# A change to a kernel

A Trainium2 kernel in raw Bass. Each change is traced through the code before it is run; then its result is given, and at the end why.

## The inputs

From the reference program:

~~~python
kernel_name = 'mk_prb_d1_jaxref_r8_56cd9b'
~~~

The reference program's inputs, by name, type and shape:

~~~text
L0_attn_query: float32 [16, 512, 128]
L0_attn_W_qkv: float32 [384, 128]
L0_attn_b_qkv: float32 [384]
L0_attn_W_out: float32 [128, 128]
L0_attn_b_out: float32 [128]
L0_attn_quantum_weights: float32 [4, 8, 8]
L0_attn_photonic_phases: float32 [16, 128]
L0_attn_entanglement_gates: float32 [3, 8, 4]
L0_attn_superposition_logits: float32 [4]
L0_ffn_Wg: float32 [128, 8]
L0_ffn_W1: float32 [8, 128, 512]
L0_ffn_b1: float32 [8, 512]
L0_ffn_W2: float32 [8, 512, 128]
L0_ffn_b2: float32 [8, 128]
~~~

## The kernel

This version passes the check below. Parts that the changes do not touch are left out, as marked.

~~~python
import math
from contextlib import ExitStack
import concourse.bass as bass
from concourse import mybir
ALU = mybir.AluOpType
ACT = mybir.ActivationFunctionType
F32 = mybir.dt.float32
BF16 = mybir.dt.bfloat16
I32 = mybir.dt.int32
U32 = mybir.dt.uint32
AX_X = mybir.AxisListType.X
P = 128
T = 4
BT = P * T
C = 128
NH = 8
HD = C // NH
NT = NH - 1
NC = 4
DEPTH = 3
E = 8
HID = 512
# ... lines 23 to 29 stand in the diff
PI_HI = 6.28125
PI_MID = 0.0019350051879882812
# ... lines 32 to 34 left out
GROUP = 4
GT = GROUP * T
TILES = 2 * GROUP * BT // P + E - 1
# ... lines 38 to 44 left out
OWN_UNITS = [u for u in UNITS if u not in POOL_UNITS]
PE_UNITS = [("weighted", 0), ("weighted", 1), ("weighted", 5)]
ABS_PARTS = [part for t in range(T)
# ... lines 48 to 50 left out
XS = 2
XN = 6
YS = 6
WS = 3
FS = 4
GS = 2
class Signal:
    def __init__(self, sem, per):
        self.sem, self.per = sem, per
    def value(self, k, n=None):
        return k * self.per + (self.per if n is None else n)
class Landing:
    def __init__(self, sems, dmas=1):
        self.sems, self.dmas = sems, dmas
    def of(self, k):
        return self.sems[k % len(self.sems)]
    def value(self, k):
        return (k // len(self.sems) + 1) * 16 * self.dmas
def bc_mid(ap, n):
    return ap.unsqueeze(1).to_broadcast([ap.shape[0], n, ap.shape[1]])
def bc_last(ap, n):
    return ap.unsqueeze(2).to_broadcast([ap.shape[0], ap.shape[1], n])
def build(nc, query, W_qkv, b_qkv, W_out, b_out, quantum_weights, photonic_phases, entanglement_gates,
          superposition_logits, Wg, W1, b1, W2, b2, out):
    B, S, _ = query.shape
    NB = B * S // BT
# ... lines 77 to 79 left out
    w_cat = nc.dram_tensor("w_cat", [E, P, WCOLS], F32, kind="Internal").ap()
    rows_in = [nc.dram_tensor(f"rows_in_{n}", [ROWS, C], F32, kind="Internal").ap() for n in range(GS)]
    rows_out = [nc.dram_tensor(f"rows_out_{n}", [ROWS, C], F32, kind="Internal").ap() for n in range(GS)]
# ... lines 83 to 89 stand in the diff
        g, r = b // GROUP, b % GROUP
        combine_step[b] = max(min(GROUP * g + 3 + (r + 1) // 2, NB), GROUP + r // 2, b + 1)
    combined_at = {}
    for b in range(NB):
        combined_at.setdefault(combine_step[b], []).append(b)
    combine_order = [b for k in sorted(combined_at) for b in combined_at[k]]
    with ExitStack() as ctx:
        def sb(name, shape, dtype=F32):
            return ctx.enter_context(nc.sbuf_tensor(name, shape, dtype))
        def psum(name, shape):
            return ctx.enter_context(nc.psum_tensor(name, shape, F32))
        def sem(name):
            return ctx.enter_context(nc.semaphore(name))
        def signal(name, per=1):
            return Signal(sem(name), per)
# ... lines 105 to 129 left out
        a_plus = sb("a_plus", [P, DEPTH * NT])
        a_minus = sb("a_minus", [P, DEPTH * NT])
# ... lines 132 to 152 left out
        vsum = sb("vsum", [P, T, HD])
        f_tmp = sb("f_tmp", [P, 3, T, HD])
# ... lines 155 to 178 stand in the diff
        pr = sb("pr", [P, 3, T, NH * NH])
        power = pr[:, 0]
# ... lines 181 to 201 left out
        tile_expert = sb("tile_expert", [1, GS, TILES], I32)
# ... lines 203 to 209 left out
        wqkv_rows = hid.rearrange("p a c n -> p (a c n)")[:, 0:QKV].rearrange("p (r c) -> p r c", r=3)
        wout_rows = hid.rearrange("p a c n -> p (a c n)")[:, QKV:QKV + C]
        b1_rows = turned[0:E * HC, 0, 0, :]
        b_in = got[0:96, 0].rearrange("p k t c -> p (k t c)")[:, 0:QKV]
        b_rest = got[0:96, 0].rearrange("p k t c -> p (k t c)")[:, 512:512 + QKV]
        ps_h = psum("ps_h", [P, 2, HC, P])
        ps_r = psum("ps_r", [P, 2, 512])
# ... lines 217 to 222 left out
        weights_in = sem("weights_in")
        params_in = sem("params_in")
        bias_in = sem("bias_in")
# ... lines 226 to 239 left out
        entangle_consts = sem("entangle_consts")
# ... lines 241 to 256 left out
        scores_ready = signal("scores_ready")
# ... lines 258 to 269 left out
        z0_ready = signal("z0_ready", 2)
        d0_ready = signal("d0_ready", 4)
# ... lines 272 to 279 stand in the diff
        k_psum = signal("k_psum", T)
        q_psum = signal("q_psum", T)
        kq_copied = signal("kq_copied", T)
        own_prod = signal("own_prod", len(OWN_UNITS))
# ... lines 284 to 317 left out
        hidden_ready = signal("hidden_ready", HC)
        added_step = signal("added_step", 2 * T)
# ... lines 320 to 328 stand in the diff
            at, n = ANGLES[name]
            return table[:, at:at + n]
# ... lines 331 to 365 left out
        def mat(name):
            return mats[:, MATS.index(name), :]
# ... lines 368 to 374 left out
        def _(sp):
            def load_x(k):
                if k >= XS:
                    sp.wait_ge(xn_ready.sem, xn_ready.value(k - XS))
                src = x_dram[k * BT:(k + 1) * BT, :].rearrange("(t p) c -> p t c", p=P)
                sp.dma_start(x_sb[:, k % XS], src).then_inc(x_loaded.of(k), 16)
            def load_base(k):
                if k >= YS:
                    sp.wait_ge(stored.of(k), stored.value(k - YS))
                src = x_dram[k * BT:(k + 1) * BT, :].rearrange("(t p) c -> p t c", p=P)
                sp.dma_start(yacc[:, k % YS], src).then_inc(base_loaded.of(k), 16)
            def store(k):
                sp.wait_ge(added_step.sem, added_step.value(combine_order.index(k)))
                dst = out_dram[k * BT:(k + 1) * BT, :].rearrange("(t p) c -> p t c", p=P)
                sp.dma_start(dst, yacc[:, k % YS]).then_inc(stored.of(k), 16)
            def load_tile(n):
                g, s = n // TILES, n % TILES
                if s == 0:
# ... lines 393 to 401 stand in the diff
                if s == 0:
                    sp.wait_ge(scattered[g], 16 * 2 * GT)
                sp.dma_start(x_tile[:, n % WS, :], rows_in[g % GS][rows_at(n), :]).then_inc(rows_landed.of(n), 16)
            def store_tile(n):
                sp.wait_ge(turn_copied.sem, turn_copied.value(y_turn(n)))
# ... lines 407 to 415 stand in the diff
            sp.dma_start(prow[:, 0:16], diag.unsqueeze(0), allow_slow_non_contiguous=True).then_inc(params_in, 16)
            sp.dma_start(prow[:, 16:112], entanglement_gates.rearrange("a b c -> (a b c)").unsqueeze(0)).then_inc(params_in, 16)
            sp.dma_start(prow[:, 112:116], quantum_weights[:, 0, 0].unsqueeze(0), allow_slow_non_contiguous=True).then_inc(params_in, 16)
            sp.dma_start(prow[:, 116:120], superposition_logits.unsqueeze(0)).then_inc(params_in, 16)
            sp.dma_start(b1_rows, b1.rearrange("e (c p) -> (e c) p", p=P)).then_inc(small_in, 16)
            sp.dma_start(b_out_row[:], b_out.unsqueeze(0)).then_inc(small_in, 16)
            load_x(XS)
            sp.wait_ge(zeroed, 1)
            for rows in rows_in:
                dst = rows.rearrange("(p a n) c -> p a (n c)", p=P, a=3)
                sp.dma_start(dst, zeros.unsqueeze(1).to_broadcast([P, 3, ROWS // 3])).then_inc(rows_cleared, 16)
            sp.dma_start(w_cat[:, :, 0:HID], W1).then_inc(cat_made, 16)
            for c in range(HC):
                sp.dma_start(w_cat[:, :, HID + c * C:HID + (c + 1) * C],
                             W2[:, c * P:(c + 1) * P, :]).then_inc(cat_made, 16)
# ... lines 431 to 443 stand in the diff
                    s = n % TILES
                    if s == 0:
# ... lines 446 to 450 left out
            for b in combined_at.get(NB, []):
                store(b)
            for b in range(NB - YS, NB):
                sp.wait_ge(stored.of(b), stored.value(b))
# ... lines 455 to 461 stand in the diff
            last.then_inc(setup_psum, 1)
            pe.wait_ge(params_in, 64)
# ... lines 464 to 466 left out
            nc.tensor.transpose(ps_q[:, 0:E * HC], b1_rows, ident[0:E * HC, 0:E * HC]).then_inc(setup_psum, 1)
            pe.wait_ge(ones_made, 2)
            nc.tensor.matmul(ps_f[:, 0, :], ones[:], below_diag[:], start=True, stop=True).then_inc(setup_psum, 1)
            def tile_turn(n, sig):
                pe.wait_ge(rows_landed.of(n), rows_landed.value(n))
# ... lines 472 to 476 left out
            def tile_up(n):
# ... lines 478 to 481 left out
                for c in range(HC):
                    last = nc.tensor.matmul(ps_h[:, n % 2, c, :], w_tile[:, n % WS, c * P:(c + 1) * P],
# ... lines 484 to 492 left out
            def tiles(k, first, last):
                for n in step_tiles.get(k, [])[first:last]:
                    s = n % TILES
                    if s == 0:
                        tile_turn(n, turn_psum)
                        tile_turn(n + 1, turn_psum)
                        tile_up(n)
                    if s + 1 < TILES:
                        tile_up(n + 1)
                    if s + 2 < TILES:
                        tile_turn(n + 2, x_turned)
                    tile_down(n)
# ... lines 505 to 556 left out
            def project_out(k):
                pe.wait_ge(mT_ready.sem, mT_ready.value(k))
                for t in range(T):
                    at = slice(t * P, (t + 1) * P)
                    nc.tensor.matmul(ps_t[:, at], measT[:, at], w_outT[:], start=True, stop=False)
                    last = nc.tensor.matmul(ps_t[:, at], ones[0:1, :], b_out_row[:], start=False, stop=True)
                last.then_inc(o_psum.sem, 1)
            def control_tiles(k):
# ... lines 565 to 567 left out
                for g in range(2):
                    for t in range(T):
                        last = nc.tensor.transpose(ps_r[:, g, t * P:(t + 1) * P], a0[:, t, g, 0:C], ident[:])
                    last.then_inc(ct_psum.sem, 1)
            def target_tiles(k):
                for g in range(2):
                    pe.wait_ge(sq0_ready.sem, sq0_ready.value(k, g + 1))
                    for t in range(T):
                        last = nc.tensor.transpose(ps_r[:, g, t * P:(t + 1) * P], a0[:, t, g, HD:HC1], ident[:])
                    last.then_inc(ct_psum.sem, 1)
            def grow(depth, g, sig):
                for bank, m in enumerate((mat(f"a{depth}p"), mat(f"a{depth}m"))):
                    nc.tensor.matmul(ps_r[:, bank, :], m, sqx[:, g, :], start=True, stop=False)
                    nc.tensor.matmul(ps_r[:, bank, :], m, sqy[:, g, :], start=False, stop=True).then_inc(sig.sem, 1)
            def grow_once(k):
                if k == 0:
                    pe.wait_ge(entangle_consts, 1)
                pe.wait_ge(sq1_ready.sem, sq1_ready.value(k))
# ... lines 586 to 614 stand in the diff
                    pe.wait_ge(kq_copied.sem, kq_copied.value(k, t))
                at = slice(t * P, (t + 1) * P)
                nc.tensor.transpose(ps_k[:, 0:C], fxT[:, 1, at], ident[:])
                nc.tensor.transpose(ps_k[:, C:2 * C], fyT[:, 1, at], ident[:])
                nc.tensor.matmul(ps_k[:, 2 * C:3 * C], fyT[:, 1, at], ident[:], start=True, stop=False)
                nc.tensor.matmul(ps_k[:, 2 * C:3 * C], fxT[:, 1, at], neg_ident[:], start=False, stop=True)
# ... lines 621 to 631 stand in the diff
                    pe.wait_ge(scores_ready.sem, scores_ready.value(j - 1))
                turn_x(j)
                score(j)
            project(0, range(T))
# ... lines 636 to 669 stand in the diff
                    elif exists(o):
                        pe.wait_ge(attn_added.sem, attn_added.value(o))
# ... lines 672 to 681 stand in the diff
                    else:
                        pe.wait_ge(rank_read.sem, rank_read.value(routed))
                    turn_x(j)
# ... lines 685 to 691 stand in the diff
                    if exists(j):
                        pe.wait_ge(scores_ready.sem, scores_ready.value(j))
                    else:
                        pe.wait_ge(abs_ready.sem, abs_ready.value(k, 1))
# ... lines 696 to 702 stand in the diff
        def _(act):
            act.wait_ge(setup_psum, 1)
            act.activation(w_proj[:], ps_t[:, 0:QKV], ACT.Copy).then_inc(setup_copied, 1)
            act.activation(w_outT[:], ps_t[:, QKV:QKV + C], ACT.Copy).then_inc(setup_copied, 1)
            act.wait_ge(setup_psum, 2)
            act.activation(par[:], ps_k[:, 0:120], ACT.Copy).then_inc(setup_copied, 1)
            act.wait_ge(setup_psum, 3)
            act.activation(b1_cols[:], ps_q[:, 0:E * HC], ACT.Copy).then_inc(setup_copied, 1)
            def angle_tables():
                act.wait_ge(angles_reduced, 1)
                act.activation(sin_t, rem, ACT.Sin).then_inc(const_act, 1)
# ... lines 714 to 725 left out
            def layer_norm(k):
                act.wait_ge(ln_step.sem, ln_step.value(k))
                act.wait_ge(x_loaded.of(k), x_loaded.value(k))
                if k >= XN:
                    act.wait_ge(xT_psum.sem, xT_psum.value(k - XN))
                    act.wait_ge(scattered[(k - XN) // GROUP], 16 * 2 * GT)
                for t in range(T):
                    act.activation(xn[:, k % XN, t, :], x_sb[:, k % XS, t, :], ACT.Identity,
                                   bias=moments[:, 3, t:t + 1], scale=rstd[:, t:t + 1]).then_inc(xn_ready.sem, 1)
            def copy_xT(k):
# ... lines 736 to 738 left out
                act.activation(xnT[:, k % XN, :], ps_t[:], ACT.Copy).then_inc(xnT_ready.sem, 1)
            def copy_proj(k, at):
                if k >= 1:
# ... lines 742 to 748 stand in the diff
                    act.activation(qkv[:, t, :], p_cols, ACT.Copy).then_inc(qkv_ready.sem, 1)
                    act.activation(sq[:, t, :], p_cols, ACT.Square).then_inc(sq_ready.sem, 1)
# ... lines 751 to 755 left out
            def control0(k):
                for g in range(2):
                    act.wait_ge(ct_psum.sem, ct_psum.value(k, g + 1))
                    act.activation(sqx[:, g, :], ps_r[:, g, :], ACT.Square).then_inc(sq0_ready.sem, 1)
                act.wait_ge(sq0_ready.sem, sq0_ready.value(k))
                if k == 0:
                    act.wait_ge(entangle_consts, 1)
                for z, at in ((z0p, 0), (z0m, 2)):
                    act.activation(z, sqx[:], ACT.Identity, bias=cols[:, at + 1:at + 2],
                                   scale=cols[:, at:at + 1]).then_inc(z0_ready.sem, 1)
            def control1(k):
                act.wait_ge(d0_ready.sem, d0_ready.value(k))
                act.activation(sqx[:], x1[:], ACT.Square).then_inc(sq1_ready.sem, 1)
                act.activation(sqy[:], y1[:], ACT.Square).then_inc(sq1_ready.sem, 1)
            def control2(k):
# ... lines 771 to 784 stand in the diff
                    act.wait_ge(own_prod.sem, own_prod.value(k - 1, T))
                    act.wait_ge(pool_prod.sem, pool_prod.value(k - 1, 2))
                act.activation(kq[:, t].rearrange("p n c -> p (n c)"), ps_k[:], ACT.Copy).then_inc(kq_copied.sem, 1)
# ... lines 788 to 790 left out
            def copy_sums(g):
                act.wait_ge(sums_psum.sem, sums_psum.value(g))
                act.activation(tile_sums[:], ps_t[:, 0:P], ACT.Copy).then_inc(sums_copied.sem, 1)
            def score_exp(k):
# ... lines 795 to 798 left out
                for c in range(NC):
                    act.activation(expo[:, :, c, :], below[:], ACT.Exp,
                                   scale=gain[:, c:c + 1]).then_inc(exp_ready.sem, 1)
# ... lines 802 to 837 left out
            def tiles(k, first, last):
                for n in step_tiles.get(k, [])[first:last]:
                    s = n % TILES
                    if s == 0:
                        copy_turn(x_turn(n), slice(0, 1))
                        copy_turn(x_turn(n + 1), slice(0, 1))
                        gelu(n)
                    if s + 1 < TILES:
                        gelu(n + 1)
                    copy_turn(y_turn(n), slice(0 if s + 2 < TILES else 1, 2))
            def copy_mT(k):
                act.wait_ge(mT_psum.sem, mT_psum.value(k))
                if k >= 1:
# ... lines 851 to 911 stand in the diff
                    abs_sign(k, 1)
                    abs_sign(k, 2)
# ... lines 914 to 920 stand in the diff
        def _(pool):
# ... lines 922 to 934 left out
                pool.wait_ge(bias_split, done[0])
# ... lines 936 to 942 stand in the diff
            split(pool.tensor_copy(b_parts[64:96, :], b_rest[64:96, :]))
# ... lines 944 to 947 left out
            def products(k, unit):
                n = POOL_UNITS.index(unit)
                slot_summed(pool, k, POOL_UNITS, 1, n)
                if unit[0] == "pattern":
                    pool.wait_ge(kq_copied.sem, kq_copied.value(k, PATTERN_SETS[unit[1]][-1][0] + 1))
                    for part, q, other in pattern_operands(k, unit[1]):
                        last = pool.tensor_tensor(set_of(2, part), q, other, ALU.mult)
                else:
                    pool.wait_ge(amp_ready.sem, amp_ready.value(k))
                    w, v = weighted_operands(k, unit[1])
                    last = pool.tensor_tensor(weighted_slot(2, unit[1]), w, v, ALU.mult)
# ... lines 959 to 1010 left out
        def _(dve):
            steps = [0]
            def const(ins, named=None):
                if named is None:
                    steps[0] += 1
                    ins.then_inc(const_step, 1)
                    dve.wait_ge(const_step, steps[0])
                else:
                    ins.then_inc(named, 1)
                    dve.wait_ge(named, 1)
# ... lines 1021 to 1026 left out
            def angle_constants():
# ... lines 1028 to 1035 left out
                const(dve.tensor_tensor(ang_of(ang, "gamma").rearrange("p (h d) -> p h d", d=HD), bc_mid(phases, NH),
                                        bc_last(psi[:], HD), ALU.subtract))
# ... lines 1038 to 1044 left out
                const(dve.tensor_tensor(ang_of(ang, "turn"), fr1[:], fr2[:], ALU.subtract))
# ... lines 1046 to 1071 left out
                for n, (table, name, factor) in enumerate(((cos_t, "gamma", alpha[:, 0:NT]),
# ... lines 1073 to 1075 left out
                    const(dve.tensor_tensor(k_tmp[:, n].rearrange("p (h d) -> p h d", d=HD),
                                            ang_of(table, name)[:, 0:NT * HD].rearrange("p (h d) -> p h d", d=HD),
                                            bc_last(factor, HD), ALU.mult))
                const(dve.memset(k1x[:, NT * HD:C], 0.0))
                const(dve.memset(k1y[:, NT * HD:C], 0.0))
# ... lines 1081 to 1087 stand in the diff
                const(dve.tensor_scalar(neg_ident[:], ident[:], -1.0, None, ALU.mult))
                def place(name, at, of, row):
                    n = row.shape[1]
# ... lines 1091 to 1108 stand in the diff
                const(dve.tensor_reduce(same_expert[:], ident[:].rearrange("p (t e) -> p e t", e=E), AX_X, ALU.add))
                dve.tensor_tensor(earlier_tile[:].rearrange("p (t e) -> p t e", e=E),
                                  below_diag[:].rearrange("p (t e) -> p t e", e=E), bc_mid(same_expert[:], GT),
                                  ALU.mult).then_inc(route_consts, 1)
                dve.wait_ge(setup_psum, 4)
                dve.tensor_scalar(grid[:], ps_f[0:1, 0, 0:TILES], float(P), None, ALU.mult).then_inc(route_consts, 1)
# ... lines 1115 to 1117 left out
            def layer_norm_stats(k):
                dve.wait_ge(x_loaded.of(k), x_loaded.value(k))
# ... lines 1120 to 1251 left out
            def products(k, unit):
# ... lines 1253 to 1260 left out
                else:
                    dve.wait_ge(amp_ready.sem, amp_ready.value(k))
                    w, v = weighted_operands(k, unit[1])
                    last = dve.tensor_tensor(weighted_slot(slot, unit[1]), w, v, ALU.mult)
                last.then_inc(own_prod.sem, 1)
            def sums(k, unit):
# ... lines 1267 to 1273 left out
                if kind == "pattern":
                    (t, _), (t2, _) = PATTERN_SETS[m]
                    dst = pat[:, t, 0:2, :] if t == t2 else pat[:, t:t2 + 1, 2, :]
                    src = prod[:, slot, :].rearrange("p (n g d) -> p n g d", n=2, d=HD)
                else:
# ... lines 1279 to 1283 left out
                    dst = u[:, t, c:c + 2, :].rearrange("p c e -> p (c e)")
                    src = prod[:, slot, :].rearrange("p (g j) -> p g j", j=NH)
                dve.tensor_reduce(dst, src, AX_X, ALU.add).then_inc(summed.sem, 1)
            def spread(k):
# ... lines 1288 to 1294 stand in the diff
            def grown(k, z_psum, done, src, dst):
                for g in range(2):
                    for bank in range(2):
                        dve.wait_ge(z_psum.sem, z_psum.value(k, 2 * g + bank + 1))
                        dve.scalar_tensor_tensor(dst[bank][:, g, :], ps_r[:, bank, :], 1.0, src[bank][:, g, :],
# ... lines 1300 to 1308 stand in the diff
                a, b, c = (pat[:, :, n, :] for n in range(3))
                tt(pr[:, 1], a, b, ALU.subtract, power_step)
                tt(pr[:, 0], a, b, ALU.add, power_step)
# ... lines 1312 to 1320 left out
                rows = power.rearrange("p t (i j) -> p (t i) j", j=NH)
# ... lines 1322 to 1325 left out
            def probabilities(k):
                dve.wait_ge(exp_ready.sem, exp_ready.value(k))
                rows = expo[:].rearrange("p t c (i j) -> p (t c i) j", j=NH)
# ... lines 1329 to 1352 left out
            def combine(k):
                g, at = k // GROUP, combine_order.index(k)
                dve.wait_ge(got_landed.of(at), got_landed.value(at))
                dve.wait_ge(gates_step.sem, gates_step.value(g))
                dve.wait_ge(attn_added.sem, attn_added.value(k))
                for choice in range(2):
                    for t in range(T):
                        if choice == 1:
                            dve.wait_ge(added_step.sem, added_step.value(at, t + 1))
                        tile = k % GROUP * T + t
                        dve.scalar_tensor_tensor(yacc[:, k % YS, t, :], got[:, at % 2, choice, t, :],
                                                 gates[:, g % GS, choice, tile:tile + 1], yacc[:, k % YS, t, :],
# ... lines 1365 to 1371 stand in the diff
            for k in STEPS:
                o, n, j, routed = k - 1, k + 1, ln_block(k), routed_group(k)
# ... lines 1374 to 1411 left out
                    combine(b)
                if exists(j):
# ... lines 1414 to 1419 stand in the diff
                    value_phase(n)
                if exists(j):
                    invert_sd(j)
                if exists(k):
                    products(k, ("weighted", 0))
                    products(k, ("weighted", 2))
                    sums(k, ("weighted", 2))
                    products(k, ("weighted", 3))
                    products(k, ("weighted", 5))
                    sums(k, ("weighted", 3))
                if exists(n):
                    grown_twice(n)
                if exists(k):
                    sums(k, ("weighted", 4))
                if exists(j):
                    keep_scores(j)
                if exists(k):
                    products(k, ("weighted", 7))
                    sums(k, ("weighted", 7))
_INS = ["query", "W_qkv", "b_qkv", "W_out", "b_out", "quantum_weights", "photonic_phases", "entanglement_gates",
        "superposition_logits"]
_FFN = ["Wg", "W1", "b1", "W2", "b2"]
def kernel(**inputs):
# ... lines 1443 to 1448 left out
    for name in ["L0_attn_" + n for n in _INS] + ["L0_ffn_" + n for n in _FFN]:
        a = _np.ascontiguousarray(inputs[name])
        arrays[f"in_{name}_dram"] = a
        args.append(nc.dram_tensor(f"in_{name}_dram", a.shape, _mybir.dt.from_np(a.dtype), kind="ExternalInput").ap())
    shape = inputs["L0_attn_query"].shape
    args.append(nc.dram_tensor("out_0_dram", shape, _mybir.dt.float32, kind="ExternalOutput").ap())
# ... lines 1455 to 1457 left out
~~~

## The check

Each version is built for the chip and then run in the instruction-level simulator with its race detector on. The run must end, and the outputs must be finite and agree with the reference within bounds. A version can fail by a data race, a semaphore race, a deadlock, NaN or inf, wrong values, a read of memory that it has not written, or a refusal by the build. The simulator fills memory that was never written with NaN and refuses most reads of bytes that still belong to an earlier tile. The race detector takes semaphore waits and drains, with what follows from them, as order. Queue order serves between TensorE's matmuls and transposes, except in the row-tile case below; on another engine it does not order a compute instruction's write after an earlier compute instruction's read, whatever the distance. It also counts as data races, when nothing orders them, two engines on one PSUM bank and 32-partition quadrant, reads included; two matmuls from different row tiles of one tiling mode into one bank and quadrant; and two Pool instructions in which different Q7 cores both read or both write the same 16 partitions, the cores being counted from each operand's start partition. A wait on an engine's compute instruction covers its earlier compute instructions. Most reads of SBUF or PSUM bytes last written under another tensor's name are refused, padding included.

## Change 1, to the kernel above

~~~diff
--- before.py
+++ after.py
@@ -23,7 +23,7 @@
 HC = HID // P
 QKV = 3 * C
 HC1 = C + HD
-MATS = ("a1p", "a1m", "a2p", "a2m", "rc", "rs", "rs_neg", "qc", "qs", "qs_neg")
+MATS = ("a1p", "a1m", "a2p", "a2m")
 ANGLES = dict(gamma=(0, 128), eta=(128, 112), theta=(240, 21), turn=(261, 8), twop=(269, 16), p=(285, 16), qw=(301, 4))
 NANG = 305
 TWO_PI = 2.0 * math.pi
@@ -83,7 +83,8 @@
     step_tiles = {}
     for g in range(NG):
         for s in range(TILES):
-            step_tiles.setdefault(GROUP * g + s * 3 // TILES + (1 if g == 0 else 0), []).append(g * TILES + s)
+            at = GROUP * g - 1 + s * GROUP // TILES if g else (s + 6) * 3 // (TILES + 6)
+            step_tiles.setdefault(at, []).append(g * TILES + s)
     NTILES = NG * TILES
     combine_step = {}
     for b in range(NB):
@@ -155,24 +156,25 @@
         phase = sb("phase", [P, 2, T, HD])
         sqx = sb("sqx", [P, 2, BT])
         sqy = sb("sqy", [P, 2, BT])
-        x1 = sb("x1", [P, 2, BT])
-        y1 = sb("y1", [P, 2, BT])
+        xy1 = sb("xy1", [P, 2, 2, BT])
+        x1, y1 = xy1[:, 0], xy1[:, 1]
         xy2 = sb("xy2", [P, 2, 2, BT])
         x2, y2 = xy2[:, 0], xy2[:, 1]
         z0p, z0m = xy2[:, 0], xy2[:, 1]
         sq = xy2.rearrange("p a g c -> p (a g c)")[:, 0:T * QKV].rearrange("p (t c) -> p t c", t=T)
-        fxT = sb("fxT", [P, 2, BT])
-        fyT = sb("fyT", [P, 2, BT])
+        fxyT = sb("fxyT", [P, 2, 2, BT])
+        fxT, fyT = fxyT[:, 0], fxyT[:, 1]
         kq = sb("kq", [P, T, 4, C])
         mats = sb("mats", [P, len(MATS), P])
         neg_ident = sb("neg_ident", [P, P])
-        cols = sb("cols", [P, 4])
+        cols = sb("cols", [P, 7])
         prod = sb("prod", [P, 3, 2048])
         ang, kk, rem = (prod[:, 0, n * NANG:(n + 1) * NANG] for n in range(3))
         k_tmp = prod[:, 1, 0:4 * NT * HD].rearrange("p (n e) -> p n e", n=4)
         col_tmp = prod[:, 1, 1024:1024 + P]
         k1x = prod[:, 1, 1152:1152 + C]
         k1y = prod[:, 1, 1280:1280 + C]
+        turn_row = prod[:, 1, 1408:1408 + 3 * C].rearrange("p (n c) -> p n c", n=3)
         sin_t = prod[:, 2, 0:NANG]
         cos_t = prod[:, 2, 512:512 + NANG]
         pat = sb("pat", [P, T, 3, NH * NH])
@@ -272,8 +274,10 @@
         sq1_ready = signal("sq1_ready", 2)
         z1_psum = signal("z1_psum", 4)
         d1_ready = signal("d1_ready", 4)
-        xy_psum = signal("xy_psum", 4)
-        xy_copied = signal("xy_copied", 4)
+        first_passed = sem("first_passed")
+        turn_made = signal("turn_made", 2)
+        xy_turned = signal("xy_turned", 2)
+        last_passed = sem("last_passed")
         sq2_ready = signal("sq2_ready", 2)
         z2_psum = signal("z2_psum", 4)
         d2_ready = signal("d2_ready", 4)
@@ -320,9 +324,11 @@
         block = ctx.enter_context(nc.Block())
         STEPS = range(-1, NB + 1)
         def ln_block(k):
-            return k + GROUP + 1
+            return k + GROUP + 2
         def routed_group(k):
-            return (k + 1) // GROUP if k % GROUP == GROUP - 1 and k + 1 < NB else None
+            if k == -1:
+                return 0
+            return (k + 2) // GROUP if k % GROUP == 2 and k + 2 < NB else None
         def exists(k):
             return 0 <= k < NB
         def ang_of(table, name):
@@ -393,9 +399,9 @@
                     sp.wait_ge(rows_ready.sem, rows_ready.value(g))
                     if g == 0:
                         sp.wait_ge(cat_made, 16 * (HC + 2))
+                e = sp.value_load(tile_expert[0:1, g % GS, s:s + 1], min_val=0, max_val=E - 1)
                 if n >= WS:
                     sp.wait_ge(turn_psum.sem, turn_psum.value(y_turn(n - WS)))
-                e = sp.value_load(tile_expert[0:1, g % GS, s:s + 1], min_val=0, max_val=E - 1)
                 sp.dma_start(w_tile[:, n % WS, :], w_cat[bass.ds(e, 1), :, :].rearrange("e p c -> p (e c)")
                              ).then_inc(w_landed.of(n), 16)
                 sp.dma_start(b2_tile[:, n % WS, :], b2[bass.ds(e, 1), :]).then_inc(w_landed.of(n), 16)
@@ -407,9 +413,15 @@
                 sp.dma_start(rows_out[n // TILES % GS][rows_at(n), :], turned[:, y_turn(n) % FS, 1, :]).then_inc(y_stored.of(n), 16)
             for k in range(XS):
                 load_x(k)
-            sp.dma_start(b_in, b_qkv.unsqueeze(0).to_broadcast([96, QKV])).then_inc(bias_in, 16)
-            sp.dma_start(wqkv_rows, W_qkv.rearrange("(r p) c -> p r c", p=P)).then_inc(weights_in, 16)
-            sp.dma_start(wout_rows, W_out).then_inc(weights_in, 16)
+            qk, v_at = 2 * C, 2 * C + (NH - 2) * HD
+            for dst, src in ((slice(0, qk), slice(0, qk)), (slice(qk, qk + 2 * HD), slice(v_at, QKV)),
+                             (slice(qk + 2 * HD, QKV), slice(qk, v_at))):
+                sp.dma_start(b_in[:, dst], b_qkv[src].unsqueeze(0).to_broadcast([96, dst.stop - dst.start])).then_inc(bias_in, 16)
+            sp.dma_start(wqkv_rows[:, 0:2, :], W_qkv[0:qk, :].rearrange("(r p) c -> p r c", p=P)).then_inc(weights_in, 16)
+            sp.dma_start(wqkv_rows[0:2 * HD, 2, :], W_qkv[v_at:QKV, :]).then_inc(weights_in, 16)
+            sp.dma_start(wqkv_rows[2 * HD:P, 2, :], W_qkv[qk:v_at, :]).then_inc(weights_in, 16)
+            sp.dma_start(wout_rows[:, 0:2 * HD], W_out[:, (NH - 2) * HD:C]).then_inc(weights_in, 16)
+            sp.dma_start(wout_rows[:, 2 * HD:C], W_out[:, 0:(NH - 2) * HD]).then_inc(weights_in, 16)
             sp.dma_start(w_gate[:], Wg).then_inc(weights_in, 16)
             flat = photonic_phases.rearrange("a b -> (a b)")
             diag = flat[0:(HD - 1) * (C + 1) + 1:C + 1]
@@ -431,13 +443,13 @@
             sp.wait_ge(setup_copied, 4)
             sp.dma_start(w_cat[:, :, HID + HC * C:WCOLS].rearrange("e p c -> p e c"),
                          b1_cols.rearrange("p (e c) -> p e c", e=E)).then_inc(cat_made, 16)
-            for k in range(XS + 1, GROUP + 1):
+            for k in range(XS + 1, GROUP + 2):
                 load_x(k)
             for k in STEPS:
                 for b in combined_at.get(k - 1, []):
                     store(b)
-                if exists(k + GROUP + 2):
-                    load_x(k + GROUP + 2)
+                if exists(ln_block(k + 1)):
+                    load_x(ln_block(k + 1))
                 if exists(k):
                     load_base(k)
                 for n in step_tiles.get(k, []):
@@ -455,7 +467,7 @@
         @block.tensor
         def _(pe):
             pe.wait_ge(ident_made, 2)
-            pe.wait_ge(weights_in, 48)
+            pe.wait_ge(weights_in, 96)
             for r in range(3):
                 last = nc.tensor.transpose(ps_t[:, r * P:(r + 1) * P], wqkv_rows[:, r, :], ident[:])
             last = nc.tensor.transpose(ps_t[:, 3 * P:4 * P], wout_rows, ident[:])
@@ -586,29 +598,18 @@
                 grow(1, 0, z1_psum)
                 pe.wait_ge(d1_ready.sem, d1_ready.value(k, 2))
                 grow(1, 1, z1_psum)
-            def turn(k):
-                pe.wait_ge(d1_ready.sem, d1_ready.value(k))
-                for g in range(2):
-                    if g > 0:
-                        pe.wait_ge(xy_copied.sem, xy_copied.value(k, 2))
-                    for bank, parts in enumerate(((("rc", x2), ("rs_neg", y2), ("qc", x1), ("qs_neg", y1)),
-                                                  (("rc", y2), ("rs", x2), ("qc", y1), ("qs", x1)))):
-                        for n, (m, src) in enumerate(parts):
-                            last = nc.tensor.matmul(ps_r[:, bank, :], mat(m), src[:, g, :], start=(n == 0), stop=(n == 3))
-                        last.then_inc(xy_psum.sem, 1)
             def grow_twice(k):
                 pe.wait_ge(sq2_ready.sem, sq2_ready.value(k))
-                pe.wait_ge(xy_copied.sem, xy_copied.value(k))
+                pe.wait_ge(d1_ready.sem, d1_ready.value(k))
                 grow(2, 0, z2_psum)
                 pe.wait_ge(d2_ready.sem, d2_ready.value(k, 2))
                 grow(2, 1, z2_psum)
-            def tile_operands(k, t):
+            def k_operands(k, t):
                 if t == 0:
                     pe.wait_ge(d2_ready.sem, d2_ready.value(k))
                     pe.wait_ge(sq_ready.sem, sq_ready.value(k))
                     if k >= 1:
                         pe.wait_ge(kq_copied.sem, kq_copied.value(k - 1))
-                        pe.wait_ge(own_prod.sem, own_prod.value(k - 1, T))
                 elif t == 1 and exists(k + 1):
                     pe.wait_ge(sq_ready.sem, sq_ready.value(k + 1))
                 else:
@@ -621,11 +622,15 @@
                 nc.tensor.matmul(ps_k[:, 3 * C:4 * C], fxT[:, 0, at], ident[:], start=True, stop=False)
                 nc.tensor.matmul(ps_k[:, 3 * C:4 * C], fyT[:, 0, at], ident[:],
                                  start=False, stop=True).then_inc(k_psum.sem, 1)
+            def q_operands(k, t):
                 if t >= 1:
                     pe.wait_ge(own_prod.sem, own_prod.value(k, t))
+                elif k >= 1:
+                    pe.wait_ge(own_prod.sem, own_prod.value(k - 1, T))
+                at = slice(t * P, (t + 1) * P)
                 nc.tensor.transpose(ps_q[:, 0:C], fxT[:, 0, at], ident[:])
                 nc.tensor.transpose(ps_q[:, C:2 * C], fyT[:, 0, at], ident[:]).then_inc(q_psum.sem, 1)
-            for j in range(GROUP):
+            for j in range(GROUP + 1):
                 if j == 0:
                     pe.wait_ge(setup_copied, 2)
                 else:
@@ -636,34 +641,42 @@
             for k in STEPS:
                 o, n, j, far, routed = k - 1, k + 1, ln_block(k), k + 2, routed_group(k)
                 if exists(k):
-                    tile_operands(k, 1)
-                tiles(k, 0, 2)
+                    k_operands(k, 1)
+                tiles(k, 0, 1)
+                if exists(k):
+                    q_operands(k, 1)
+                tiles(k, 1, 2)
+                if exists(k):
+                    k_operands(k, 2)
+                tiles(k, 2, 3)
+                if exists(k):
+                    q_operands(k, 2)
                 if exists(n):
                     control_tiles(n)
-                tiles(k, 2, 3)
+                tiles(k, 3, 4)
                 if exists(n):
                     target_tiles(n)
                 if exists(o):
                     turn_m(o)
+                if exists(k):
+                    k_operands(k, 3)
+                    q_operands(k, 3)
+                if exists(o):
                     project_out(o)
-                tiles(k, 3, 5)
-                if exists(k):
-                    tile_operands(k, 2)
+                tiles(k, 4, 5)
                 if routed is not None:
                     if exists(o):
                         pe.wait_ge(attn_added.sem, attn_added.value(o))
                     else:
-                        pe.wait_ge(scores_ready.sem, scores_ready.value(GROUP - 1))
+                        pe.wait_ge(scores_ready.sem, scores_ready.value(GROUP))
                     rank_rows(routed)
-                tiles(k, 5, 7)
-                if exists(k):
-                    tile_operands(k, 3)
                 if exists(n):
                     grow_once(n)
+                tiles(k, 5, 6)
+                tiles(k, 6, 7)
+                if exists(n):
+                    grow_twice(n)
                 tiles(k, 7, 8)
-                if exists(n):
-                    turn(n)
-                tiles(k, 8, 9)
                 if exists(k):
                     if routed is not None:
                         pe.wait_ge(rank_read.sem, rank_read.value(routed))
@@ -672,10 +685,8 @@
                     sums(k, ("weighted", 0))
                     sums(k, ("weighted", 1))
                 if exists(n):
-                    grow_twice(n)
-                tiles(k, 9, 10)
-                if exists(n):
-                    tile_operands(n, 0)
+                    k_operands(n, 0)
+                    q_operands(n, 0)
                 if exists(j):
                     if exists(k):
                         pe.wait_ge(abs_ready.sem, abs_ready.value(k, 1))
@@ -685,7 +696,7 @@
                     score(j)
                 if exists(far):
                     project(far, [0])
-                tiles(k, 10, 11)
+                tiles(k, 8, 9)
                 if exists(far):
                     project(far, [1])
                 if exists(k):
@@ -696,7 +707,7 @@
                     sums(k, ("weighted", 5))
                 if exists(far):
                     project(far, [2])
-                tiles(k, 11, None)
+                tiles(k, 9, None)
                 if exists(far):
                     project(far, [3])
         @block.scalar
@@ -742,7 +753,7 @@
                     o = k - 1
                     act.wait_ge(v_ready.sem, v_ready.value(o))
                     act.wait_ge(a0_ready.sem, a0_ready.value(o))
-                    act.wait_ge(xy_psum.sem, xy_psum.value(o))
+                    act.wait_ge(xy_turned.sem, xy_turned.value(o))
                     act.wait_ge(sq2_ready.sem, sq2_ready.value(o))
                 for t in at:
                     act.wait_ge(proj_psum.sem, proj_psum.value(k, t + 1))
@@ -771,14 +782,16 @@
                 act.wait_ge(d1_ready.sem, d1_ready.value(k))
                 act.activation(sqx[:], x2, ACT.Square).then_inc(sq2_ready.sem, 1)
                 act.activation(sqy[:], y2, ACT.Square).then_inc(sq2_ready.sem, 1)
-            def copy_turned(k):
-                if k >= 1:
-                    act.wait_ge(k_psum.sem, k_psum.value(k - 1))
-                    act.wait_ge(q_psum.sem, q_psum.value(k - 1))
-                for g in range(2):
-                    for bank, dst in enumerate((fxT, fyT)):
-                        act.wait_ge(xy_psum.sem, xy_psum.value(k, 2 * g + bank + 1))
-                        act.activation(dst[:, g, :], ps_r[:, bank, :], ACT.Copy).then_inc(xy_copied.sem, 1)
+            def pass_first(k):
+                act.wait_ge(sq1_ready.sem, sq1_ready.value(k))
+                act.dma_start(xy1[0:HD], xy1[NT * HD:C]).then_inc(first_passed, 16)
+            def turn(k):
+                act.wait_ge(d1_ready.sem, d1_ready.value(k))
+                act.activation(x1, y2, ACT.Copy, scale=cols[:, 5:6]).then_inc(turn_made.sem, 1)
+                act.activation(y1, x2, ACT.Copy, scale=cols[:, 6:7]).then_inc(turn_made.sem, 1)
+            def pass_last(k):
+                act.wait_ge(xy_turned.sem, xy_turned.value(k))
+                act.dma_start(fxyT[HD:2 * HD], fxyT[0:HD]).then_inc(last_passed, 16)
             def copy_tile(k, t):
                 act.wait_ge(k_psum.sem, k_psum.value(k, t + 1))
                 if t == 0 and k >= 1:
@@ -851,61 +864,63 @@
                     act.wait_ge(o_psum.sem, o_psum.value(k - 1))
                 act.activation(measT[:], ps_t[:], ACT.Copy).then_inc(mT_ready.sem, 1)
             angle_tables()
-            for j in range(GROUP):
+            for j in range(GROUP + 1):
                 ln_sd(j)
                 layer_norm(j)
                 copy_xT(j)
             copy_proj(0, range(T))
             for k in STEPS:
                 o, n, j, far, routed = k - 1, k + 1, ln_block(k), k + 2, routed_group(k)
+                if exists(k):
+                    copy_tile(k, 1)
                 if exists(o):
                     abs_sign(o, 4)
-                if exists(k):
-                    copy_tile(k, 1)
                 if exists(n):
                     norm_sqrt(n)
-                tiles(k, 0, 2)
+                tiles(k, 0, 1)
+                tiles(k, 1, 2)
+                if exists(k):
+                    copy_tile(k, 2)
                 tiles(k, 2, 3)
                 if exists(n):
                     control0(n)
+                tiles(k, 3, 4)
                 if exists(o):
                     copy_mT(o)
-                tiles(k, 3, 5)
-                if exists(k):
-                    copy_tile(k, 2)
+                if exists(k):
+                    copy_tile(k, 3)
+                if exists(n):
+                    control1(n)
+                    pass_first(n)
+                tiles(k, 4, 5)
                 if routed is not None:
                     copy_sums(routed)
-                tiles(k, 5, 7)
-                if exists(n):
-                    control1(n)
-                if exists(k):
-                    copy_tile(k, 3)
-                tiles(k, 7, 8)
-                if routed is not None:
                     router_softmax(routed)
+                tiles(k, 5, 6)
                 if exists(k):
                     score_exp(k)
                 if exists(n):
                     control2(n)
+                    turn(n)
                 if exists(k):
                     amplitude(k)
                 if exists(j):
                     ln_sd(j)
                 if exists(n):
-                    copy_turned(n)
-                tiles(k, 8, 9)
+                    pass_last(n)
+                tiles(k, 6, 7)
+                tiles(k, 7, 8)
                 if exists(k):
                     abs_sign(k, 0)
                 if exists(j):
                     layer_norm(j)
-                tiles(k, 9, 10)
                 if exists(n):
                     copy_tile(n, 0)
                 if exists(j):
                     copy_xT(j)
                 if exists(far):
                     copy_proj(far, [0])
-                tiles(k, 10, 11)
+                tiles(k, 8, 9)
                 if exists(far):
                     copy_proj(far, [1])
                 if exists(k):
@@ -914,7 +929,7 @@
                     abs_sign(k, 3)
                 if exists(far):
                     copy_proj(far, [2])
-                tiles(k, 11, None)
+                tiles(k, 9, None)
                 if exists(far):
                     copy_proj(far, [3])
         @block.gpsimd
@@ -936,7 +951,7 @@
             split(pool.memset(pick[:], 0.0))
             for row in (0, 32, 64):
                 split(pool.memset(pick[row:row + 1, :], 1.0))
-            pool.wait_ge(bias_in, 16)
+            pool.wait_ge(bias_in, 48)
             split(pool.tensor_copy(b_parts[:], b_in))
             split(pool.tensor_tensor(b_rest, b_in, b_parts[:], ALU.subtract))
             split(pool.tensor_copy(b_parts[32:64, :], b_rest[32:64, :]))
@@ -1081,7 +1096,13 @@
                 const(dve.tensor_tensor(k1x[:, 0:NT * HD], k_tmp[:, 0], k_tmp[:, 1], ALU.add))
                 const(dve.tensor_tensor(k1y[:, 0:NT * HD], k_tmp[:, 2], k_tmp[:, 3], ALU.add))
                 dve.wait_ge(ident_made, 2)
-                for n, row in enumerate((k1x, ang_of(cos_t, "gamma"), k1y, ang_of(sin_t, "gamma"))):
+                ct, st = ang_of(cos_t, "turn"), ang_of(sin_t, "turn")
+                for n, turned_by in ((0, ct), (1, st)):
+                    const(dve.tensor_copy(turn_row[:, n, HD:C].rearrange("p (h d) -> p h d", d=HD), bc_last(turned_by[:, 0:NT], HD)))
+                    const(dve.tensor_copy(turn_row[:, n, 0:HD], turned_by[:, NT:NH].to_broadcast([P, HD])))
+                const(dve.tensor_scalar(turn_row[:, 2, :], turn_row[:, 1, :], -1.0, None, ALU.mult))
+                for n, row in enumerate((k1x, ang_of(cos_t, "gamma"), k1y, ang_of(sin_t, "gamma"), turn_row[:, 0, :],
+                                         turn_row[:, 2, :], turn_row[:, 1, :])):
                     const(dve.tensor_tensor(col_tmp, ident[:], row, ALU.mult))
                     const(dve.tensor_reduce(cols[:, n:n + 1], col_tmp, AX_X, ALU.add))
                 const(dve.memset(mats[:], 0.0))
@@ -1091,18 +1112,15 @@
                     const(dve.tensor_tensor(mat(name)[:, at * HD:(at + n) * HD].rearrange("p (h d) -> p h d", d=HD),
                                             ident[:, of * HD:(of + n) * HD].rearrange("p (h d) -> p h d", d=HD),
                                             bc_last(row, HD), ALU.mult))
-                for depth, at, of in ((1, 1, 0), (2, 0, 1)):
+                for depth in (1, 2):
                     rows = slice(depth * NT, (depth + 1) * NT)
-                    place(f"a{depth}p", at, of, a_plus[:, rows])
-                    place(f"a{depth}m", at, of, a_minus[:, rows])
-                ct, st = ang_of(cos_t, "turn"), ang_of(sin_t, "turn")
-                place("rc", 0, 2, ct[:, 1:NT])
-                place("rs", 0, 2, st[:, 1:NT])
-                for at in (NT - 1, NT):
-                    place("qc", at, NT, ct[:, NT:NH])
-                    place("qs", at, NT, st[:, NT:NH])
-                const(dve.tensor_scalar(mat("rs_neg"), mat("rs"), -1.0, None, ALU.mult))
-                const(dve.tensor_scalar(mat("qs_neg"), mat("qs"), -1.0, None, ALU.mult), entangle_consts)
+                    for name, factors in ((f"a{depth}p", a_plus[:, rows]), (f"a{depth}m", a_minus[:, rows])):
+                        if depth == 1:
+                            place(name, 1, 0, factors)
+                        else:
+                            place(name, 2, 1, factors[:, 0:NT - 1])
+                            place(name, 0, NT, factors[:, NT - 1:NT])
+                const(dve.tensor_copy(cols[:, 0:1], cols[:, 0:1]), entangle_consts)
             def route_constants():
                 dve.wait_ge(ident_made, 2)
                 dve.wait_ge(ones_made, 2)
@@ -1288,7 +1306,7 @@
                 dve.wait_ge(z0_ready.sem, z0_ready.value(k))
                 dve.wait_ge(ct_psum.sem, ct_psum.value(k))
                 if k >= 1:
-                    dve.wait_ge(xy_psum.sem, xy_psum.value(k - 1))
+                    dve.wait_ge(xy_turned.sem, xy_turned.value(k - 1))
                 for z, dst in ((z0p, x1), (z0m, y1)):
                     for g in range(2):
                         tt(dst[:, g, :], ps_r[:, g, :], z[:, g, :], ALU.mult, d0_ready)
@@ -1300,9 +1318,17 @@
                                                  ALU.add, ALU.mult).then_inc(done.sem, 1)
             def grown_once(k):
                 dve.wait_ge(d0_ready.sem, d0_ready.value(k))
+                dve.wait_ge(first_passed, 16 * (k + 1))
                 grown(k, z1_psum, d1_ready, (x1, y1), (x2, y2))
+            def turned_states(k):
+                if k >= 1:
+                    dve.wait_ge(k_psum.sem, k_psum.value(k - 1))
+                    dve.wait_ge(q_psum.sem, q_psum.value(k - 1))
+                for n, (dst, src, add) in enumerate(((fxT, x2, x1), (fyT, y2, y1))):
+                    dve.wait_ge(turn_made.sem, turn_made.value(k, n + 1))
+                    dve.scalar_tensor_tensor(dst, src, cols[:, 4:5], add, ALU.mult, ALU.add).then_inc(xy_turned.sem, 1)
             def grown_twice(k):
-                dve.wait_ge(xy_copied.sem, xy_copied.value(k))
+                dve.wait_ge(last_passed, 16 * (k + 1))
                 grown(k, z2_psum, d2_ready, (fxT, fyT), (fxT, fyT))
             def pattern_power(k):
                 pattern_summed(dve, k)
@@ -1365,7 +1391,7 @@
                                                  ALU.mult, ALU.add).then_inc(added_step.sem, 1)
             angle_constants()
             route_constants()
-            for j in range(GROUP):
+            for j in range(GROUP + 1):
                 layer_norm_stats(j)
                 invert_sd(j)
                 keep_scores(j)
@@ -1414,6 +1440,8 @@
                     layer_norm_stats(j)
                 if routed is not None:
                     route_gates(routed)
+                if exists(n):
+                    turned_states(n)
                 if exists(k):
                     probabilities(k)
                 if exists(n):
~~~

### Trace

1. Hunks in order.
- `MATS` loses six matrices. `step_tiles` changes for every group.
- `x1`/`y1` become views of `xy1`, and `fxT`/`fyT` views of `fxyT`. `cols` grows to 7 and `turn_row` is carved from `prod[:, 1]`.
- Semaphores `xy_psum` and `xy_copied` go. `first_passed`, `turn_made`, `xy_turned` and `last_passed` come in.
- `ln_block` is one block later and `routed_group` one step earlier, except for group 0, which stays at step −1.
- `value_load` moves ahead of a wait.
- Bias and weight loads are split to permute the V heads. `weights_in` is awaited at 96 and `bias_in` at 48.
- PE: the `turn` matmuls go, `tile_operands` splits into `k_operands` and `q_operands`, and the step is reordered, with `grow_twice(n)` moved up.
- ACT: `pass_first`, `turn` and `pass_last` are new, and the order changes.
- DVE: constants change, `turned_states` is new, and `grown_twice` waits on `last_passed`.

2. Load counts. `weights_in` now has two DMAs for Q/K and part of V, one for the rest of V, two for W_out and one for `Wg`: 6 × 16 = 96. The three bias DMAs give 48. `v_at` = 256 + 96 = 352, so `wqkv_rows[0:32, 2]` takes rows 352:384 and `[32:128]` takes rows 256:352. Shapes agree.

3. Does the algebra hold without the rotation matrices? The old `rc` gave output head i (0..5) from head i+2 with factor `ct[i+1]`, and `qc` gave heads 6 and 7 from `x1` head 7 with `ct[7]`. In the new layout head r stands for old head (r-2) mod 8. Head r ≥ 1 gets `turned_by[r-1]`, so rows 2..7 agree. Head 0 holds `x1` head 7 after `pass_first`; matrix `a1` has zero output there, so (0 + 1)·x1 carries it into `x2`. It gets `ct[7]`. `pass_last` copies head 0 to head 1. Depth 2 places heads 2..7 from 1..6 and head 0 from 7, the old map shifted. V and W_out are permuted to match. Signs: `cols` 5 is −s and 6 is s, so x1 = −s·y2 and y1 = s·x2, as in the old sums.

4. Is the new buffer traffic ordered?
- `pass_first` waits for `sq1_ready`, which follows `d0_ready`. `grown_once` waits `first_passed` at 16(k+1) before reading `x1`.
- `turn` overwrites `x1` after all of `d1_ready`, when DVE has read it.
- `turned_states` waits `k_psum` and `q_psum` of k−1 before writing `fxT`.
- `pass_last` waits `xy_turned`, and `grown_twice` waits `last_passed`.
- The next DMA on each pass semaphore needs a DVE instruction issued after the previous wait, so increments do not mix.
- `copy_proj` and the next `d0` write wait `xy_turned`.

These accesses are ordered.

5. Constants. `turn_row` ends at 1408 + 384 = 1792, inside 2048, and starts where `k1y` ends. `cols` 4..6 are written before the final `tensor_copy` raises `entangle_consts`. All reads by ACT and PE sit behind that wait, and DVE waits on each `const`.

6. Tile slices. TILES = 39. Group 0 gives 9, 15 and 15 tiles at steps 0..2. Group 1 starts at step 3 and ends at step 6. PE and ACT both cut 0–1, …, 8–9, 9–None, so none is lost. Routing at step 2 has blocks 4..7 scored, since block 7 is normalised at step 1. Block 4's scores are now kept before group 0 is routed; whether that score buffer is doubled stands in left-out lines.

7. Does the new PE position of `grow_twice(n)` agree with DVE's order? PE in step k now runs: `grow_twice(n)`, then `tiles(k, 7, 8)`, then `sums(k, ("weighted", 0))` and `("weighted", 1)`. Before, both sums came ahead of `grow_twice`. Inside `grow_twice`, after `grow(2, 0, z2_psum)`, stands `pe.wait_ge(d2_ready.sem, d2_ready.value(k, 2))`. Those two increments come from DVE's `grown_twice(n)`.

8. DVE's printed tail, untouched by the diff: products w0, products w2, sums w2, products w3, products w5, sums w3, and only then `grown_twice(n)`. Do these products need PE's sum of w0? `prod` is `[P, 3, 2048]`. Pool uses slot 2 (`weighted_slot(2, ...)`, `set_of(2, part)`), leaving DVE slots 0 and 1. A weighted unit's source is `prod[:, slot, :]` over (g j): the destination has two c of NH·HD = 128 entries with j = 8, so 2048 elements, a full slot.

9. Count live units by hand at step 0 (k = 0, n = 1). w0 and w2 fill the two slots. DVE itself sums w2, which frees one. Then w3 and w5 are both produced before `sums(k, ("weighted", 3))`. Without w0's sum, w0, w3 and w5 would be live in two slots. So w0's slot must be freed first, and `PE_UNITS` gives w0 to PE. The guarded form is printed for Pool as `slot_summed(pool, k, POOL_UNITS, 1, n)`; DVE's equivalent lies in lines 1253 to 1260, left out, but the pigeonhole makes a wait there necessary for the passing version to be race-free.

10. The cycle follows. DVE stops at products w3 or w5, waiting for PE's sum of w0. PE's sum of w0 is queued behind `grow_twice(1)`, which waits for `d2_ready.value(1, 2)`. DVE raises that only in `grown_twice(1)`, queued behind w3 and w5. The queues issue in order, so neither moves. The old order had PE sum w0 first, and no other printed PE line sums w0 earlier. Step −1 escapes since `exists(-1)` is false and no products run; step 0 is the first with both k and n.

11. Could ACT break the loop? `amplitude(0)` comes after `turn(1)` and needs `probabilities(0)`, which follows `turned_states(1)` on DVE; these complete. ACT then runs on to `copy_tile(1, 0)`, which needs PE's `k_operands(1, 0)`, also behind the blocked wait. Nothing releases PE.

12. Weighing. The state rewrite closes in algebra and in ordering. The score buffer at routing is open but unseen. The PE/DVE cycle at step 0 stands on every schedule, given the slot wait that two slots demand. Forecast: the run hangs with PE waiting on `d2_ready` and DVE on the freed slot.

Verdict before the run: it deadlocks (chance of passing: 6 in 100).

### Result

The version deadlocked.

~~~text
DeadlockException: Deadlock detected!
simulate(): machine quiescent with 21 timeline(s) still parked — deadlock:
  Core 0: PE waits for DVE, DVE waits for PE.
  Core 0: PE is stuck at I-4132 (Matmult, kernel.py:592): d2_ready (Sem180) is 4 and must be >= 6. DVE I-14239 (TensorScalarPtr, kernel.py:1317) would add 1, but comes 7 instructions after I-14229, where DVE is stuck; 59 more instructions would add to it.
  Core 0: DVE is stuck at I-14229 (EventSemaphore, just before kernel.py:1282): pe_sum (Sem188) is 0 and must be >= 1. PE I-4161 (Matmult, kernel.py:560) would add 1, but comes 24 instructions after I-4132, where PE is stuck; 47 more instructions would add to it.
  Core 0: SP is stuck at I-317 (DMACopy, kernel.py:413): turn_copied (Sem217) is 9 and must be >= 10. ACT I-9189 (Activation, kernel.py:843) would add 1, but comes 6 instructions after I-9181, where ACT is stuck; 154 more instructions would add to it.
  Core 0: PL is stuck at I-12476 (EventSemaphore, just before kernel.py:973): pe_sum (Sem188) is 0 and must be >= 2. PE I-4161 (Matmult, kernel.py:560) would add 1, but comes 24 instructions after I-4132, where PE is stuck; 47 more instructions would add to it.
  Core 0: ACT is stuc
~~~

## Trying a fix

Steps 7 to 10 found it: PE's `grow_twice(n)` lacks `d2_ready` 6 at I-4132, DVE at I-14229 lacks `pe_sum` 1, raised by I-4161. PE must sum w0 before `grow_twice(n)`; moving the sums keeps the growth ahead of `tiles(k, 7, 8)`. ACT's line is cut.

~~~diff
--- before.py
+++ after.py
@@ -675,7 +675,4 @@
                 tiles(k, 5, 6)
                 tiles(k, 6, 7)
-                if exists(n):
-                    grow_twice(n)
-                tiles(k, 7, 8)
                 if exists(k):
                     if routed is not None:
@@ -685,4 +682,7 @@
                     sums(k, ("weighted", 0))
                     sums(k, ("weighted", 1))
+                if exists(n):
+                    grow_twice(n)
+                tiles(k, 7, 8)
                 if exists(n):
                     k_operands(n, 0)
~~~

PE's sums of w0 and w1 now precede `d2_ready`. Their products need `amplitude(k)`, which ACT issues before `pass_last(n)` and `tiles(k, 6, 7)`, so no new cycle shows in printed lines. The waits and increment counts stay the same. The remaining risk is a hidden fault: block 4's scores are kept before group 0 is routed, in a buffer whose size is not printed, and later steps have not yet run. Chance of passing: 77 in 100.

The patched version passed the check.

The run confirms the cause: with the two PE sums moved, every step ends and the values agree; it was not run on a chip. The patch cures the fault. "PE must sum w0 before `grow_twice(n)`" is too strong: DVE's `grown_twice(n)` could instead go straight after `products(k, ("weighted", 0))`; that order follows from the printed lines. The chosen place gives up starting `grow_twice(n)` before the w0 and w1 products are ready.

## Why change 1 failed

The deciding rule comes from the code and the message: two in-order queues each wait for an instruction queued behind the other's wait. In the starting kernel PE summed w0 and w1 before `grow_twice(n)`, which protected the same DVE order.

A chip would likely hang too (not run): the Trainium skill's page "Debugging Trainium Hangs" lists unsatisfiable semaphore waits as a cause, and the cycle holds at any timing.

The trace in hindsight. The trace's forecast was right: step 7 found PE's new order and steps 8 to 10 closed the cycle.

Step 11 is false: "ACT then runs on to `copy_tile(1, 0)`". In ACT's order `tiles(k, 7, 8)` stands earlier, and PE's matching slice is behind `grow_twice`. `turn_copied` at 9 is likely two first copies plus tiles 0 to 6, so ACT likely parks in tile 7's slice.

Steps 8 and 9 inferred the two DVE slots and the slot wait, whose lines are left out; the message settles the wait, not which product is stuck. The score buffer doubt of step 6 is settled for the simulator, since the patched version passes without touching it.

To carry over. When a change moves work earlier on one engine's queue, list the waits inside the moved block and check that the producing engine reaches each increment without first waiting, directly or through another engine, for something now queued behind that block.
